# A change to a kernel

A Trainium2 kernel in raw Bass. Each change is traced through the code before it is run; then its result is given, and at the end why.

## The inputs

From the reference program:

~~~python
kernel_name = 'mk_sandwich_d1_jaxref_r4_667b44'
~~~

The reference program's inputs, by name, type and shape:

~~~text
L0_attn_x: float32 [2, 2048, 256]
L0_attn_Wq: float32 [1024, 256]
L0_attn_Wk: float32 [1024, 256]
L0_attn_Wv: float32 [1024, 256]
L0_attn_Wa: float32 [1024, 256]
L0_attn_ba: float32 [1024]
L0_attn_Wb: float32 [16, 256]
L0_attn_bb: float32 [16]
L0_attn_Wg: float32 [16, 256]
L0_attn_bg: float32 [16]
L0_attn_WaR: float32 [1024, 256]
L0_attn_baR: float32 [1024]
L0_attn_Wo: float32 [256, 1024]
L0_attn_ln_w: float32 [256]
L0_attn_ln_b: float32 [256]
L0_ffn_router_w: float32 [64, 256]
L0_ffn_e_bias: float32 [64]
L0_ffn_Wg: float32 [64, 256, 128]
L0_ffn_Wu: float32 [64, 256, 128]
L0_ffn_Wd: float32 [64, 128, 256]
L0_ffn_SWg: float32 [256, 256]
L0_ffn_SWu: float32 [256, 256]
L0_ffn_SWd: float32 [256, 256]
~~~

## The kernel

This version passes the check below. Parts that the changes do not touch are left out, as marked.

~~~python
import collections
from contextlib import ExitStack
import concourse.bass as bass
from concourse import mybir
ALU = mybir.AluOpType
ACT = mybir.ActivationFunctionType
F32 = mybir.dt.float32
AX_X = mybir.AxisListType.X
P = 128
C = 64
NB = 6
NW = 2
Q = 32
EPS = 1e-5
K_TINY = 1e-24
STREAMS = [(0, 0), (0, 1), (1, 0), (1, 1)]
E = 64
G = 8
SCALE = 2.5
BIG = 3.0e38
TOP = 8
TILES = 320
TABLE = TILES * P + P
BLOCKS = 32
X_RING = 6
Y_RING = 3
ROW = 256 + 1
TAIL = 5600
# ... lines 29 to 35 stand in the diff
def order_of_jobs(n, chunks):
    front, route = n + 1 < chunks, n >= 1
    def two(kind):
        return [(kind, "0"), (kind, "1")]
    ends = [("A", f"{g}{h}") for g, h in STREAMS] * front
    if n < 0:
        return ends + two("V")
    jobs = [("XT", "")] * front + two("KS") + two("a") * front + two("KR") + two("r") * front + [("BG", "")] * front
    jobs += [("RT", "")] + [("PQ", str(i)) for i in range(4)] + two("k") * front + [("RL", "")] + two("RQ")
    jobs += [("KT", f"{g}{h}") for g in range(2) for h in range(2)] + two("q") * front + [("SG", "")]
    jobs += two("Z") + two("X") + two("PR") + two("U") + two("SU") + two("NS") * front + two("O") + [("SD", "")]
    jobs += two("W") + two("RU") + ends + [("RK", "")] * route + [("OUT", "")] + two("V") * front
    return jobs
class Order:
    def __init__(self, chunks):
        self.chunks = chunks
        self.engine, self.emptied, self.done, self.before = {}, {}, {}, {}
        for table, banks in ((SMALL, NB), (WIDE, NW)):
            mine = [(n, kind, kind + i) for n in range(-1, chunks) for kind, i in order_of_jobs(n, chunks) if kind in table]
            seen = collections.Counter()
            signalled = 0
            for p, (n, kind, name) in enumerate(mine):
                seen[table[kind]] += 1
                signalled += kind not in ("O", "PR")
                self.engine[n, name] = ("" if table is SMALL else "front_", table[kind])
                self.done[n, name] = (p, signalled)
                self.before[n, name] = (mine[p - banks][0], mine[p - banks][2]) if p >= banks else None
                self.emptied[n, name] = seen[table[kind]]
    def bank(self, t, n, name):
        p = self.done[n, name][0]
        return t.ps[p % NB] if self.engine[n, name][0] == "" else t.ps[NB + p % NW]
    def base(self, name, n):
        front, routed, ahead = min(n, self.chunks - 1), max(n - 1, 0), min(n, self.chunks - 2)
        return {"res_ready": ahead, "xhat_ready": ahead, "ln_var_ready": 2 * n + 2 * ahead, "plus_made": front,
                "queries_made": front, "coef_ready": 4 * front, "sel_ready": routed}[name]
def blank_before(n):
    return min(40 * n, TILES) if n < 2 else min(64 + 8 * n, TILES)
def wait_blank(eng, t, n):
    stored = sum(blank_before(m + 1) - blank_before(m) for m in range(n % 3, n + 1, 3))
    eng.wait_ge(t.sem[f"blank{n % 3}_stored"], 16 * stored)
def need(eng, t, name, value):
    if value > 0:
        eng.wait_ge(t.sem[name], value)
def wait_done(eng, t, o, n, name):
    eng.wait_ge(t.sem["front_mm" if o.engine[n, name][0] else "mm_done"], o.done[n, name][1])
def wait_emptied(eng, t, o, n, name):
    front, engine = o.engine[n, name]
    if engine == "out":
        eng.wait_ge(t.sem["out_emptied"], o.emptied[n, name])
    else:
        eng.wait_ge(t.sem["front_" + engine if front else engine + "_emptied"], o.emptied[n, name])
class Tensors:
    pass
def semaphores(nc, ctx, names):
    sems = {n: ctx.enter_context(nc.semaphore(n)) for n in names}
    return sems, [sems[n] for n in names]
def alloc_shared(nc, ctx):
    t = Tensors()
    def sb(name, shape, dtype=F32):
        return ctx.enter_context(nc.sbuf_tensor(name, shape, dtype))
    t.ident = sb("ident", [P, P])
    t.ps = [ctx.enter_context(nc.psum_tensor(f"bank{i}", [P, 512], F32)) for i in range(8)]
    names = ["consts_loaded", "x_loaded", "x_res_loaded",
             "mm_done", "front_mm", "dve_emptied", "act_emptied", "out_emptied", "front_dve", "front_act",
             "dve_link", "act_link", "ln_var_ready", "ln_guess_ready", "xhat_ready", "x2_made", "y_normed", "res_ready",
             "keys_squared", "norm_ready", "bg_exp_ready", "beta_ready", "key_ready",
             "coef_ready", "act_diag", "pool_diag", "restart_ready", "queries_made",
             "N_ready", "T_ready", "inv_s_ready", "inv_r_ready", "B_ready", "BR_ready", "PR_done", "O_begun", "O_done",
             "scan_done", "log_ready", "dec_ready", "plus_made", "states_ready", "pool_link", "xf_ready",
             "x2_stored", "sh_stored", "sh_ready", "sel_ready", "rec_ready",
             "late_loaded", "zeros_stored", "tiny_ready",
             "sh_sig_ready", "sh_h_ready", "tab_stored", "tab_loaded", "tab_ready", "blank0_stored", "blank1_stored", "blank2_stored",
             "w_loaded", "xT_done", "gu_done", "hT_done", "y_done", "xT_ready", "sig_ready", "h_ready", "hT_ready", "y_ready",
             "sig_link", "h_link", "y_stored0", "y_stored1", "y_stored2", "gathered0", "gathered1", "pair_added",
             "sh_loaded0", "sh_loaded1", "x2_loaded", "fin_link", "fin_var", "fin_guess", "fin_done", "out_stored0", "out_stored1"]
    names += [f"scattered{k}" for k in range(TOP)]
    names += [f"row_loaded{i}" for i in range(X_RING)]
    t.sem, t.sems = semaphores(nc, ctx, names)
    return t
def alloc_tail(nc, ctx, t):
    def sb(name, shape, dtype=F32):
        return ctx.enter_context(nc.sbuf_tensor(name, shape, dtype))
    t.tiny = sb("tiny", [P, 3])
    t.places = sb("places", [P, BLOCKS * TOP], I32)
    t.order_i, t.tab_i = sb("order_i", [P, 3], I32), sb("tab_i", [P, 3], I32)
    t.tail = sb("tail", [P, TAIL])
    take = carve(t.tail, TAIL)
    t.x_res, t.y = take(256), take(256)
    t.xrow = [take(ROW), take(ROW)]
    t.stats, t.mv, t.ln_tmp = (take(4 * n).rearrange("p (i n) -> p i n", n=n) for n in (6, 2, 2))
    t.xfs = take(2 * P).rearrange("p (k n) -> p k n", n=P)
    t.shg, t.shu, t.shd = (take(512).rearrange("p (k n) -> p k n", n=256) for i in range(3))
    t.sh_sig, t.sh_h, t.sh_y = take(2 * P), take(2 * P), take(256)
    t.upper, t.ones_sq = take(P), take(P)
    t.rw = take(2 * E).rearrange("p (k n) -> p k n", n=E)
    (t.sel, t.sel_sum, t.place, t.score, t.sfc, t.work, t.page_at, t.room, t.page_top, t.total, t.rank, t.fresh,
     t.shift, pages0, pages1) = (take(E) for i in range(15))
    t.pages = [pages0, pages1]
    t.place8 = take(TOP)
    t.e_bias, t.top = take(E), take(E).rearrange("p (g n) -> p g n", n=8)
    t.gsum, t.gtop, t.grep, t.gmask = (take(8) for i in range(4))
# ... lines 137 to 140 left out
def alloc_attention(nc, ctx, t):
# ... lines 142 to 150 left out
    t.eye = sb("eye", [P, C])
# ... lines 152 to 157 left out
    t.S, t.R = sb("S", [P, 16, C]), sb("R", [P, 16, C])
# ... lines 159 to 182 left out
    t.kT = [sb("kT_s", [P, 16, C]), sb("kT_r", [P, 16, C])]
    t.B, t.U = sb("B", [P, 16, C]), sb("U", [P, 16, C])
# ... lines 185 to 205 left out
def blk(ap):
    return ap.rearrange("p (u n) -> p u n", n=C)
# ... lines 208 to 211 left out
def route_scores(nc, t, link):
    link(nc.vector.tensor_scalar(t.score[:], t.score[:], 1.0, None, ALU.add))
    link(nc.vector.reciprocal(t.score[:], t.score[:]))
    link(nc.vector.tensor_tensor(t.sfc[:], t.score[:], t.e_bias[:], ALU.add))
# ... lines 216 to 218 left out
    link(nc.vector.tensor_tensor(t.gsum[:], t.top[:, :, 0], t.top[:, :, 1], ALU.add))
# ... lines 220 to 226 left out
def route_best(nc, t, link):
# ... lines 228 to 230 left out
    nc.vector.tensor_tensor(t.sel_sum[:], t.sel_sum[:], t.sel[:], ALU.add).then_inc(t.sem["sel_ready"], 1)
def route_weights(nc, t, link, row):
    link(nc.vector.tensor_tensor(t.work[:], t.sel[:], t.score[:], ALU.mult))
    link(nc.vector.tensor_reduce(t.wsum[:, 0:1], t.work[:], AX_X, ALU.add))
    link(nc.vector.tensor_scalar(t.wsum[:, 1:2], t.wsum[:, 0:1], 1e-20, 1.0 / SCALE, ALU.add, ALU.mult))
    link(nc.vector.reciprocal(row[:, 256:257], t.wsum[:, 1:2]))
def route_pages(nc, t, link, ps, n):
    before, after = t.pages[(n + 1) % 2], t.pages[n % 2]
    link(nc.vector.tensor_copy(t.total[:], ps[:, E:2 * E]))
    nc.vector.tensor_tensor(t.rank[:], ps[:, 0:E], t.total[:], ALU.add)
    link(nc.vector.tensor_tensor(t.fresh[:], t.total[:], t.room[:], ALU.is_gt))
    link(nc.vector.tensor_tensor_scan(after[:], t.ones_sq[:, 0:E], t.fresh[:], before[:, E - 1:E], ALU.mult, ALU.add))
# ... lines 243 to 245 left out
    nc.vector.tensor_tensor(t.rank[:], t.rank[:], t.page_at[:], ALU.add)
    link(nc.vector.tensor_tensor(t.place[:], t.place[:], t.shift[:], ALU.mult))
    nc.vector.tensor_tensor(t.shift[:], t.shift[:], t.fresh[:], ALU.mult)
    link(nc.vector.tensor_tensor(t.place[:], t.place[:], t.rank[:], ALU.add))
    nc.vector.scalar_tensor_tensor(out=t.room[:], in0=t.fresh[:], scalar=float(P), in1=t.room[:],
                                   op0=ALU.mult, op1=ALU.add)
    link(nc.vector.scalar_tensor_tensor(out=t.place[:], in0=t.place[:], scalar=1.0, in1=t.sel[:],
                                        op0=ALU.add, op1=ALU.mult))
    link(nc.vector.tensor_tensor(t.page_at[:], t.page_at[:], t.shift[:], ALU.add))
    nc.vector.scalar_tensor_tensor(out=t.page_top[:], in0=t.page_at[:], scalar=float(P), in1=t.room[:],
                                   op0=ALU.add, op1=ALU.add)
def count_pages(nc, t, n, link):
    link(nc.vector.tensor_tensor(t.page_hit[:], over(t.pages[n % 2][:], 3), bc(t.tile_of[:], E), ALU.is_le))
    return nc.vector.tensor_tensor(t.page_seen[:], t.page_seen[:], t.page_hit[:], ALU.add)
# ... lines 260 to 266 left out
def wait_scattered(eng, t, count, which=range(TOP)):
    for k in which:
        eng.wait_ge(t.sem[f"scattered{k}"], 16 * count)
# ... lines 270 to 276 left out
def shared_up(nc, t, ps):
    for w, at in ((t.shg, 0), (t.shu, 256)):
        for half in range(2):
            for kt in range(2):
                mm = nc.tensor.matmul(ps[:, at + P * half:at + P * half + P], w[:, kt, P * half:P * half + P],
                                      t.xfs[:, kt, :], start=(kt == 0), stop=(kt == 1))
    return mm
def shared_down(nc, t, ps):
    for half in range(2):
        mm = nc.tensor.matmul(ps[:, 0:256], t.sh_h[:, P * half:P * half + P], t.shd[:, half, :],
                              start=(half == 0), stop=(half == 1))
# ... lines 288 to 293 left out
def invert_steps(nc, t, link, begin, end):
    s = t.tri
    for k in range(begin, end):
        rest = Q - 1 - k
        if k == 1:
            link(nc.vector.scalar_tensor_tensor(out=s[:, 0, 2:Q], in0=s[:, 1, 2:Q], scalar=s[:, 0, 1:2], in1=s[:, 0, 2:Q],
                                                op0=ALU.mult, op1=ALU.add))
        elif k == Q - 2:
            link(nc.vector.scalar_tensor_tensor(out=s[:, 0:k, Q - 1], in0=s[:, 0:k, k], scalar=s[:, k, Q - 1:Q],
                                                in1=s[:, 0:k, Q - 1], op0=ALU.mult, op1=ALU.add))
        else:
            step = t.step[:, 0:k * rest].rearrange("p (c i) -> p c i", i=rest)
            link(nc.vector.tensor_tensor(step, s[:, 0:k, k:k + 1].broadcast_to([P, k, rest]), over(s[:, k, k + 1:Q], k), ALU.mult))
            link(nc.vector.tensor_tensor(s[:, 0:k, k + 1:Q], s[:, 0:k, k + 1:Q], step, ALU.add))
# ... lines 308 to 310 left out
        mm = nc.tensor.matmul(ps[:, 256 * m:256 * m + 256], t.ones_pair[:, :],
                              squares[:, 512 * i + 256 * m:512 * i + 256 * m + 256], start=True, stop=True)
# ... lines 313 to 330 left out
def row_coefficients(nc, t, beta):
    for g, h in STREAMS:
        half = slice(8 * h, 8 * h + 8)
        nc.gpsimd.tensor_tensor(t.L[g][:, half, :], bc(beta[:, g, half], C), over(t.neg_strict[:], 8),
                                ALU.mult).then_inc(t.sem["coef_ready"], 1)
def attention(nc, t, chunks, X, d):
    o = Order(chunks)
    with nc.Block() as block:
        half = [slice(8 * h, 8 * h + 8) for h in range(2)]
# ... lines 340 to 371 left out
        def _(pe):
# ... lines 373 to 395 left out
            def crossed(n, name, pairs):
                banks = [begin(n, f"{name}0"), begin(n, f"{name}1")]
                for ins in four(banks, odd_unit, pairs):
                    ins.then_inc(t.sem["mm_done"], 1)
# ... lines 400 to 407 left out
            def units(n, name, h, pairs):
                products(begin(n, name), h, pairs).then_inc(t.sem["mm_done"], 1)
            def of(x):
                return lambda r, u: x[r, u, :]
            def projection(n, name, w, i):
# ... lines 413 to 418 left out
                mm.then_inc(t.sem["front_mm"], 1)
            def triangles(n):
                need(pe, t, "plus_made", o.base("plus_made", n + 1))
                for g in range(2):
                    crossed(n, f"A{g}", [(of(t.kplus[g]), of(t.kminus[g]))])
            def values(n):
                for h in range(2):
# ... lines 426 to 434 left out
                    mm.then_inc(t.sem["mm_done"], 1)
            triangles(-1)
            values(-1)
            for n in range(chunks):
                front, route, ahead = flags(n)
                if front:
# ... lines 441 to 444 left out
                    mm.then_inc(t.sem["front_mm"], 1)
                need(pe, t, "states_ready", 2 * n - 1)
                crossed(n, "KS", [(of(t.kplus[0]), of(t.S))])
# ... lines 448 to 451 left out
                need(pe, t, "states_ready", 2 * n)
                crossed(n, "KR", [(of(t.kplus[1]), of(t.R))])
                if front:
# ... lines 455 to 457 left out
                    gate_matmuls(nc, t, ps).then_inc(t.sem["front_mm"], 1)
# ... lines 459 to 462 left out
                mm.then_inc(t.sem["front_mm"], 1)
                need(pe, t, "queries_made", o.base("queries_made", n))
                for i in range(4):
# ... lines 466 to 472 left out
                    mm.then_inc(t.sem["mm_done"], 1)
# ... lines 474 to 480 left out
                mm.then_inc(t.sem["front_mm"], 1)
                for h in range(2):
                    units(n, f"RQ{h}", h, [(of(t.kminus[1]), of(t.rqplus))])
                for g in range(2):
                    for h in range(2):
                        units(n, f"KT{g}{h}", h, [(of(t.kminus[g]), lambda r, u: t.eye[r, :])])
                if front:
                    for i in range(2):
                        projection(n, f"q{i}", t.wq, i)
                ps = begin(n, "SG")
                shared_up(nc, t, ps).then_inc(t.sem["front_mm"], 1)
                pe.wait_ge(t.sem["N_ready"], n + 1)
                for g in range(2):
                    ps = begin(n, f"Z{g}")
                    for u in range(16):
                        for j in range(2):
                            top, low = slice(C * j, C * j + Q), slice(C * j + Q, C * j + C)
                            mm = nc.tensor.matmul(ps[top, Q * u:Q * u + Q], t.L[g][low, u, 0:Q], t.N[low, 16 * g + u, :],
                                                  start=True, stop=True)
                    mm.then_inc(t.sem["mm_done"], 1)
                pe.wait_ge(t.sem["T_ready"], n + 1)
                for g in range(2):
                    wait_emptied(pe, t, o, n, f"Z{g}")
                    ps = begin(n, f"X{g}")
                    for u in range(16):
                        for j in range(2):
                            top = slice(C * j, C * j + Q)
                            mm = nc.tensor.matmul(ps[top, Q * u:Q * u + Q], t.T[top, 16 * g + u, :],
                                                  t.Z[top, 16 * g + u, :], start=True, stop=True)
                    mm.then_inc(t.sem["mm_done"], 1)
                PR = [begin(n, "PR0"), begin(n, "PR1")]
                four(PR, odd_unit, [(lambda r, u: t.pq[r, 0, u, :], of(t.S))], last=False, whole=True)
                pe.wait_ge(t.sem["B_ready"], n + 1)
                wait_emptied(pe, t, o, n, "X0")
                pe.wait_ge(t.sem["inv_s_ready"], n + 1)
                crossed(n, "U", [(of(t.inv[0]), of(t.B))])
                wait_emptied(pe, t, o, n, "U1")
# ... lines 518 to 524 stand in the diff
                        ps = begin(n, f"NS{i}")
                        norm_matmul(nc, t, ps, i).then_inc(t.sem["front_mm"], 1)
                O = [begin(n, "O0"), begin(n, "O1")]
                ins = four(O, pair_unit, [(of(t.S), lambda r, u: t.pq[r, 1, u, :]), (of(t.R), of(t.rqplus)),
                                          (of(t.U), lambda r, u: t.pqT[r, u, 1, :])], last=False, whole=True)
                ins[1].then_inc(t.sem["O_begun"], 1)
                ps = begin(n, "SD")
                wait_emptied(pe, t, o, n, "SG")
                shared_down(nc, t, ps).then_inc(t.sem["front_mm"], 1)
                wait_emptied(pe, t, o, n, "X1")
                pe.wait_ge(t.sem["inv_r_ready"], n + 1)
                pe.wait_ge(t.sem["BR_ready"], 2 * n + 2)
                crossed(n, "W", [(of(t.inv[1]), of(t.BR))])
                wait_emptied(pe, t, o, n, "W1")
# ... lines 539 to 545 stand in the diff
                    ps = begin(n, "RK")
                    pe.wait_ge(t.sem["sel_ready"], o.base("sel_ready", n + 1))
                    rank_matmuls(nc, t, ps).then_inc(t.sem["front_mm"], 1)
                ps = begin(n, "OUT")
                for h in range(2):
                    wait_emptied(pe, t, o, n, f"O{h}")
                for hp in range(8):
                    both = t.V[:, 2 * hp:2 * hp + 2, :].rearrange("p b n -> p (b n)")
                    mm = nc.tensor.matmul(ps[:, 0:256], both, t.wo[:, hp, :], start=(hp == 0), stop=(hp == 7))
                mm.then_inc(t.sem["mm_done"], 1)
                if front:
                    values(n)
        @block.vector
        def _(dve):
            links = [0]
            def link(ins):
                links[0] += 1
                ins.then_inc(t.sem["dve_link"], 1)
                dve.wait_ge(t.sem["dve_link"], links[0])
            def mm(n, name):
                wait_done(dve, t, o, n, name)
                return o.bank(t, n, name)
            def ln_stats(i, src):
                link(nc.vector.bn_stats(t.stats[:, i, :], src))
                nc.vector.bn_aggr(t.mv[:, i, :], t.stats[:, i, :]).then_inc(t.sem["ln_var_ready"], 1)
            def masked(n):
                dve.wait_ge(t.sem["coef_ready"], o.base("coef_ready", n + 1))
                for g, h in STREAMS:
                    ps = mm(n, f"A{g}{h}")
                    nc.vector.tensor_tensor(even_odd(t.L[g], h), blk(ps[:, :]), even_odd(t.L[g], h),
                                            ALU.mult).then_inc(t.sem["dve_emptied"], 1)
            def running_sum(n, gate):
                dve.wait_ge(t.sem["log_ready"], 2 * n + gate + 1)
                nc.vector.tensor_tensor_scan(t.c[:, gate, :, :].rearrange("p u n -> p (u n)"), t.restart[:],
                                             t.z[:, gate, :], 0.0, ALU.mult, ALU.add).then_inc(t.sem["scan_done"], 1)
            masked(-1)
            for n in range(chunks):
# ... lines 583 to 591 left out
                nc.vector.tensor_tensor(t.y[:], t.x_res[:], t.y[:], ALU.add).then_inc(t.sem["x2_made"], 1)
# ... lines 593 to 599 left out
                for h in range(2):
                    ps = mm(n, f"KS{h}")
                    nc.vector.tensor_tensor(even_odd(t.B, h), even_odd(t.V, h), blk(ps[:, :]),
                                            ALU.subtract).then_inc(t.sem["dve_emptied"], 1)
                wait_emptied(dve, t, o, n, "KS1")
                nc.vector.tensor_tensor(t.B[:], t.B[:], bc(t.beta[n % 2][:, 0, :], C), ALU.mult).then_inc(t.sem["B_ready"], 1)
# ... lines 606 to 610 left out
                for i in range(4):
                    ps = mm(n, f"PQ{i}")
                    nc.vector.tensor_tensor(t.pqT[:, 4 * i:4 * i + 4, :, :].rearrange("p u g n -> p u (g n)"),
                                            ps[:, :].rearrange("p (u n) -> p u n", n=2 * C),
                                            over(t.pq_mask[:].rearrange("p g n -> p (g n)"), 4),
                                            ALU.mult).then_inc(t.sem["dve_emptied"], 1)
                invert_steps(nc, t, link, 15, 20)
                for h in range(2):
                    ps = mm(n, f"RQ{h}")
                    nc.vector.tensor_tensor(t.rqT[:, half[h], :], blk(ps[:, :]), over(t.pq_mask[:, 1, :], 8),
                                            ALU.mult).then_inc(t.sem["dve_emptied"], 1)
# ... lines 622 to 624 left out
                nc.vector.transpose(t.T[:].rearrange("p n c -> p c n"), t.tri[:]).then_inc(t.sem["T_ready"], 1)
                if front:
                    wait_done(dve, t, o, n, "KT11")
                    running_sum(n, 0)
                    running_sum(n, 1)
                dve.wait_ge(t.sem["sh_sig_ready"], n + 1)
                shared_hidden_on_vector(nc, t, link, mm(n, "SG")).then_inc(t.sem["front_dve"], 1)
                if route:
                    wait_emptied(dve, t, o, n, "RL")
                    route_scores(nc, t, link)
                    route_groups(nc, t, link)
                    route_best(nc, t, link)
                for h in range(2):
                    r, rest = even_odd(t.BR, h), even_odd(t.KRt, h)
                    dve.wait_ge(t.sem["PR_done"], 2 * n + h + 1)
                    ps = o.bank(t, n, f"PR{h}")
                    nc.vector.tensor_tensor(r, even_odd(t.V, h), blk(ps[:, :]),
                                            ALU.subtract).then_inc(t.sem["dve_emptied"], 1)
                    wait_emptied(dve, t, o, n, f"PR{h}")
                    link(nc.vector.tensor_scalar(r, r, -1.0, 1.0, ALU.max, ALU.min))
                    wait_emptied(dve, t, o, n, "KR1")
                    link(nc.vector.tensor_tensor(r, r, rest, ALU.subtract))
                    nc.vector.tensor_tensor(r, r, bc(t.beta[n % 2][:, 1, h:16:2], C), ALU.mult).then_inc(t.sem["BR_ready"], 1)
                if route:
                    dve.wait_ge(t.sem["sel_ready"], o.base("sel_ready", n + 1))
                    route_weights(nc, t, link, t.xrow[n % 2])
                if front:
                    keys = t.k[:].rearrange("p u n -> p (u n)")
                    dve.wait_ge(t.sem["norm_ready"], n + 1)
                    link(nc.vector.tensor_tensor(keys, keys, t.tri[:].rearrange("p c i -> p (c i)"), ALU.mult))
                    dve.wait_ge(t.sem["dec_ready"], 2 * n + 2)
                    c2 = t.c[:].rearrange("p g u n -> p g (u n)")
                    nc.vector.tensor_tensor(c2, over(keys, 2), c2, ALU.mult)
                    nc.vector.tensor_tensor(t.kplus_both[:], over(keys, 2), t.z[:], ALU.mult).then_inc(t.sem["plus_made"], 1)
# ... lines 659 to 677 stand in the diff
                    route_pages(nc, t, link, mm(n, "RK"), n)
                    dve.sem_inc(t.sem["front_dve"], 1)
                ps = mm(n, "OUT")
                dve.wait_ge(t.sem["x2_stored"], 16 * n + 16)
                nc.vector.tensor_tensor(t.y[:], ps[:, 0:256], t.res[n % 3][:], ALU.add).then_inc(t.sem["dve_emptied"], 1)
                if route:
                    if n >= 2:
                        wait_scattered(dve, t, n - 1)
                    route_record(nc, t, link, n)
                    count_pages(nc, t, n, link)
                wait_emptied(dve, t, o, n, "OUT")
        @block.scalar
        def _(act):
            links = [0]
            def link(ins):
                links[0] += 1
                ins.then_inc(t.sem["act_link"], 1)
                act.wait_ge(t.sem["act_link"], links[0])
            def mm(n, name):
                wait_done(act, t, o, n, name)
                return o.bank(t, n, name)
            def empty(n, name, dst):
                ps = mm(n, name)
                nc.scalar.copy(dst, blk(ps[:, :])).then_inc(t.sem["act_emptied"], 1)
            def front_copy(n, name, dst):
                ps = mm(n, name)
                nc.scalar.copy(dst, blk(ps[:, :])).then_inc(t.sem["front_act"], 1)
            def layer_norm(i, order, dst, src):
                tmp = t.ln_tmp[:, i, :]
                act.wait_ge(t.sem["ln_var_ready"], order)
                nc.scalar.activation(tmp[:, 0:1], t.mv[:, i, 0:1], ACT.Copy, scale=-1.0)
                link(nc.scalar.activation(tmp[:, 1:2], t.mv[:, i, 1:2], ACT.Ln, bias=t.tiny[:, 2:3]))
                link(nc.scalar.activation(tmp[:, 1:2], tmp[:, 1:2], ACT.Exp, scale=-0.5))
                link(nc.scalar.activation(tmp[:, 0:1], tmp[:, 0:1], ACT.Copy, scale=tmp[:, 1:2]))
                return nc.scalar.activation(dst, src, ACT.Identity, bias=tmp[:, 0:1], scale=tmp[:, 1:2])
            def diagonal(n, g):
                wait_emptied(act, t, o, n, f"A{g}1")
                for q in (0, 2):
                    r = slice(Q * q, Q * q + Q)
                    ins = nc.scalar.copy(t.D[r, 16 * g:16 * g + 16, :], t.L[g][r, :, 0:Q])
                ins.then_inc(t.sem["act_diag"], 1)
            def exp_gate(n, gate):
                for i in range(2):
                    ps = mm(n, f"{'ar'[gate]}{i}")
                    for m in range(4):
                        hp = 4 * i + m
                        ins = nc.scalar.activation(t.z[:, gate, P * hp:P * hp + P], ps[:, P * m:P * m + P], ACT.Exp,
                                                   bias=t.neg_bias[:, gate, hp:hp + 1], scale=-1.0)
                    ins.then_inc(t.sem["front_act"], 1)
            def log_gate(n, gate):
                wait_emptied(act, t, o, n, f"{'ar'[gate]}1")
                nc.scalar.activation(t.z[:, gate, :], t.z[:, gate, :], ACT.Ln, bias=1.0).then_inc(t.sem["log_ready"], 1)
            def decays(n, gate):
                act.wait_ge(t.sem["scan_done"], 2 * n + gate + 1)
                link(nc.scalar.activation(t.dec[:, gate, :, :], t.c[:, gate, :, :], ACT.Exp, scale=-1.0))
                nc.scalar.activation(t.c[:, gate, :, :], t.c[:, gate, :, :], ACT.Exp).then_inc(t.sem["dec_ready"], 1)
            def empty_values(n):
# ... lines 735 to 746 stand in the diff
            for n in range(chunks):
                front, route, ahead = flags(n)
                norms = o.base("ln_var_ready", n)
                need(act, t, "queries_made", o.base("queries_made", n))
                layer_norm(2, norms + 1, t.y[:, :], t.y[:, :]).then_inc(t.sem["y_normed"], 1)
                if front:
                    ps = mm(n, "XT")
                    for kt in range(2):
                        ins = nc.scalar.activation(t.xnT[:, kt, :], ps[:, P * kt:P * kt + P], ACT.Identity,
                                                   bias=t.lnb[:, kt:kt + 1], scale=t.lnw[:, kt:kt + 1])
                    ins.then_inc(t.sem["front_act"], 1)
                layer_norm(3, norms + 2, t.xrow[n % 2][:, 0:256], t.y[:, :]).then_inc(t.sem["xf_ready"], 1)
                if ahead:
                    layer_norm(0, norms + 3, t.res[(n + 2) % 3][:, :], t.x_new[:, :]).then_inc(t.sem["res_ready"], 1)
                if front:
                    exp_gate(n, 0)
                for h in range(2):
                    empty(n, f"KR{h}", even_odd(t.KRt, h))
                if front:
                    exp_gate(n, 1)
                    gate_exp(nc, t, mm(n, "BG")).then_inc(t.sem["front_act"], 1)
                    wait_emptied(act, t, o, n, "BG")
                    link(nc.scalar.activation(t.bgz[:], t.bgz[:], ACT.Ln, bias=1.0))
                    nc.scalar.activation(t.beta[(n + 1) % 2][:], t.bgz[:], ACT.Exp, scale=-1.0).then_inc(t.sem["beta_ready"], 1)
                    log_gate(n, 0)
                ps = mm(n, "RT")
                nc.scalar.copy(t.xfs[:], ps[:, 0:2 * P].rearrange("p (k n) -> p k n", n=P)).then_inc(t.sem["front_act"], 1)
                if ahead:
                    layer_norm(1, norms + 4, t.xhat[:, :], t.res[(n + 2) % 3][:, :]).then_inc(t.sem["xhat_ready"], 1)
                if front:
                    front_copy(n, "k0", t.k[:, half[0], :])
                    front_copy(n, "k1", t.k[:, half[1], :])
                    log_gate(n, 1)
                ps = mm(n, "RL")
                nc.scalar.activation(t.score[:], ps[:, 0:E], ACT.Exp, scale=-1.0).then_inc(t.sem["front_act"], 1)
                for g in range(2):
                    for h in range(2):
                        empty(n, f"KT{g}{h}", t.kT[g][:, half[h], :])
                if front:
                    front_copy(n, "q0", t.q[:, half[0], :])
                    front_copy(n, "q1", t.q[:, half[1], :])
# ... lines 788 to 794 left out
                inverse_diagonal(0)
                inverse_diagonal(1)
                for g in range(2):
                    ps = mm(n, f"Z{g}")
                    for j in range(2):
                        r = slice(C * j, C * j + Q)
                        ins = nc.scalar.copy(t.Z[r, 16 * g:16 * g + 16, :], ps[r, :].rearrange("p (u n) -> p u n", n=Q))
                    ins.then_inc(t.sem["act_emptied"], 1)
                inverse_diagonal(2)
                inverse_diagonal(3).then_inc(t.sem["inv_s_ready"], 1)
                for g in range(2):
                    ps = mm(n, f"X{g}")
                    for j in range(2):
                        r = slice(C * j, C * j + Q)
                        ins = nc.scalar.copy(t.inv[g][r, :, Q:2 * Q], ps[r, :].rearrange("p (u n) -> p u n", n=Q))
                    ins.then_inc(t.sem["act_emptied"], 1)
                if front:
                    tri = t.tri[:].rearrange("p c i -> p (c i)")
                    act.wait_ge(t.sem["T_ready"], n + 1)
                    wait_emptied(act, t, o, n, "k1")
                    nc.scalar.activation(tri, t.k[:].rearrange("p u n -> p (u n)"),
                                         ACT.Square).then_inc(t.sem["keys_squared"], 1)
                for h in range(2):
                    empty(n, f"U{h}", even_odd(t.U, h))
                if front:
                    decays(n, 0)
                    decays(n, 1)
                    for i in range(2):
                        ps = mm(n, f"NS{i}")
                        nc.scalar.activation(tri[:, 512 * i:512 * i + 512], ps[:, :], ACT.Relu,
                                             bias=t.tiny[:, 0:1]).then_inc(t.sem["front_act"], 1)
                    wait_emptied(act, t, o, n, "NS1")
                    key_norms(nc, t, link, tri)
                ps = mm(n, "SD")
                need(act, t, "sh_stored", 16 * n)
                nc.scalar.copy(t.sh_y[:], ps[:, 0:256]).then_inc(t.sem["front_act"], 1)
                wait_emptied(act, t, o, n, "SD")
                act.sem_inc(t.sem["sh_ready"], 1)
                for h in range(2):
                    empty(n, f"W{h}", even_odd(t.B, h))
                for h in range(2):
                    act.wait_ge(t.sem["O_done"], 2 * n + h + 1)
                    nc.scalar.copy(by_pair(t.V[:], h), o.bank(t, n, f"O{h}")[:, :].rearrange("p (a b n) -> p a b n", b=2, n=C)).then_inc(t.sem["out_emptied"], 1)
                decay_state(n, 0, t.S)
                if front:
                    diagonal(n, 0)
                    diagonal(n, 1)
                decay_state(n, 1, t.R)
                if front:
                    empty_values(n)
        @block.gpsimd
        def _(pool):
            def diagonal(n):
                for g in range(2):
                    wait_emptied(pool, t, o, n, f"A{g}1")
                    for q in (1, 3):
                        r = slice(Q * q, Q * q + Q)
                        ins = nc.gpsimd.tensor_copy(t.D[r, 16 * g:16 * g + 16, :], t.L[g][r, :, Q:2 * Q])
                    ins.then_inc(t.sem["pool_diag"], 1)
                pool.wait_ge(t.sem["pool_diag"], 2 * n + 4)
            diagonal(-1)
            for n in range(chunks):
                front, route, ahead = flags(n)
                if n >= 2:
                    pool.wait_ge(t.sem["rec_ready"], n - 1)
                    for m in range(max(n - 1, 0) if n > 2 else 0, n):
                        wait_blank(pool, t, m)
                    scatter_row(nc, t, d.table, t.xrow[(n - 1) % 2], n - 1, 0)
                    scatter_row(nc, t, d.table, t.xrow[(n - 1) % 2], n - 1, 1)
                    pool.wait_ge(t.sem["x2_made"], n + 1)
                    scatter_row(nc, t, d.table, t.xrow[(n - 1) % 2], n - 1, 2)
                    pool.wait_ge(t.sem["xf_ready"], n + 1)
                    scatter_row(nc, t, d.table, t.xrow[(n - 1) % 2], n - 1, 3)
                    pool.wait_ge(t.sem["B_ready"], n + 1)
                    scatter_row(nc, t, d.table, t.xrow[(n - 1) % 2], n - 1, 4)
                    wait_scattered(pool, t, n - 1, range(5))
                pool.wait_ge(t.sem["N_ready"], n + 1)
                for q in range(4):
                    r = slice(Q * q, Q * q + Q)
                    ins = nc.gpsimd.tensor_copy(t.inv[1][r, :, Q * (q % 2):Q * (q % 2) + Q], t.N[r, 16:32, :])
                ins.then_inc(t.sem["inv_r_ready"], 1)
                pool.wait_ge(t.sem["inv_r_ready"], n + 1)
# ... lines 877 to 880 left out
                if n >= 2:
# ... lines 882 to 885 left out
                    pool.wait_ge(t.sem["O_begun"], n + 1)
# ... lines 887 to 890 left out
def first_front(nc, t, X, d, consts, late):
    with nc.Block() as block:
        half = [slice(8 * h, 8 * h + 8) for h in range(2)]
# ... lines 894 to 907 left out
        def _(pool):
# ... lines 909 to 915 left out
            nc.gpsimd.memset(t.S[:], 0.0)
# ... lines 917 to 924 left out
            nc.gpsimd.memset(t.R[:], 0.0)
# ... lines 926 to 929 left out
            pool.wait_ge(t.sem["front_act"], 2)
# ... lines 931 to 942 left out
            pool.wait_ge(t.sem["front_act"], 3)
# ... lines 944 to 946 left out
        def _(dve):
# ... lines 948 to 954 left out
            for i, (src, dst) in enumerate(((t.x_new, t.res[0]), (t.res[0], t.xhat), (t.xrow[1], t.res[1]), (t.res[1], t.xhat))):
                if i == 3:
                    dve.wait_ge(t.sem["front_mm"], 1)
# ... lines 958 to 969 left out
            for gate in range(2):
                for i in range(2):
                    dve.wait_ge(t.sem["front_mm"], 1 + 2 * gate + i + 1)
                    nc.vector.tensor_tensor(
                        t.z[:, gate, 512 * i:512 * i + 512].rearrange("p (m n) -> p m n", n=P),
                        t.ps[2 * gate + i][:, :].rearrange("p (m n) -> p m n", n=P),
                        bc(t.gate_bias[:, gate, 4 * i:4 * i + 4], P), ALU.add).then_inc(t.sem["front_dve"], 1)
            dve.wait_ge(t.sem["restart_ready"], 1)
            for gate in range(2):
                dve.wait_ge(t.sem["log_ready"], gate + 1)
                nc.vector.tensor_tensor_scan(t.c[:, gate, :, :].rearrange("p u n -> p (u n)"), t.restart[:],
                                             t.z[:, gate, :], 0.0, ALU.mult, ALU.add).then_inc(t.sem["scan_done"], 1)
            dve.wait_ge(t.sem["front_mm"], 10)
            dve.wait_ge(t.sem["bg_exp_ready"], 1)
            link(nc.vector.tensor_scalar(t.beta[0][:], t.bgz[:], 1.0, None, ALU.add))
# ... lines 985 to 991 left out
        def _(pe):
# ... lines 993 to 996 left out
            mm.then_inc(t.sem["front_mm"], 1)
            pe.wait_ge(t.sem["front_act"], 1)
            for f, w in enumerate((t.wa, t.war, t.wk)):
                for i in range(2):
# ... lines 1001 to 1005 left out
                    mm.then_inc(t.sem["front_mm"], 1)
            for i in range(2):
# ... lines 1008 to 1012 left out
                mm.then_inc(t.sem["front_mm"], 1)
            pe.wait_ge(t.sem["late_loaded"], 16 * len(late))
            pe.wait_ge(t.sem["front_dve"], 4)
            gate_matmuls(nc, t, t.ps[2]).then_inc(t.sem["front_mm"], 1)
            pe.wait_ge(t.sem["keys_squared"], 1)
            for i in range(2):
                norm_matmul(nc, t, t.ps[i], i).then_inc(t.sem["front_mm"], 1)
        @block.scalar
        def _(act):
# ... lines 1022 to 1036 left out
            act.wait_ge(t.sem["front_mm"], 1)
# ... lines 1038 to 1040 left out
            ins.then_inc(t.sem["front_act"], 1)
            ln_guess(3)
            for gate in range(2):
                act.wait_ge(t.sem["front_dve"], 2 * gate + 2)
                link(nc.scalar.activation(t.z[:, gate, :], t.z[:, gate, :], ACT.Exp, scale=-1.0))
                nc.scalar.activation(t.z[:, gate, :], t.z[:, gate, :], ACT.Ln, bias=1.0).then_inc(t.sem["log_ready"], 1)
            for h in range(2):
                act.wait_ge(t.sem["front_mm"], 5 + h + 1)
                ins = nc.scalar.copy(t.k[:, half[h], :], blk(t.ps[4 + h][:, :]))
            ins.then_inc(t.sem["front_act"], 1)
            for h in range(2):
                act.wait_ge(t.sem["front_mm"], 7 + h + 1)
                ins = nc.scalar.copy(t.q[:, half[h], :], blk(t.ps[6 + h][:, :]))
            ins.then_inc(t.sem["front_act"], 1)
# ... lines 1055 to 1058 left out
            act.wait_ge(t.sem["front_mm"], 10)
# ... lines 1060 to 1062 left out
            for i in range(2):
                act.wait_ge(t.sem["front_mm"], 11 + i)
# ... lines 1065 to 1067 left out
def last_tile(nc, t, d, chunks):
    before, row = t.xrow[(chunks - 1) % 2], t.xrow[chunks % 2]
    with nc.Block() as block:
# ... lines 1071 to 1075 left out
        def _(dve):
# ... lines 1077 to 1088 left out
            nc.vector.tensor_tensor(t.y[:], t.x_res[:], t.y[:], ALU.add).then_inc(t.sem["x2_made"], 1)
            dve.wait_ge(t.sem["x2_made"], 1)
            layernorm(3, 2, row[:, 0:256], t.y[:, :]).then_inc(t.sem["xf_ready"], 1)
            dve.wait_ge(t.sem["front_act"], 2)
# ... lines 1093 to 1097 left out
            dve.wait_ge(t.sem["front_mm"], 4)
# ... lines 1099 to 1102 left out
            link(nc.vector.tensor_reduce(t.page_order[:], t.page_seen[:], AX_X, ALU.add))
# ... lines 1104 to 1108 left out
        def _(act):
# ... lines 1110 to 1122 left out
            act.wait_ge(t.sem["front_mm"], 1)
            nc.scalar.copy(t.xfs[:], t.ps[0][:, 0:2 * P].rearrange("p (k n) -> p k n", n=P)).then_inc(
                t.sem["front_act"], 1)
            act.wait_ge(t.sem["front_mm"], 2)
            nc.scalar.activation(t.score[:], t.ps[1][:, 0:E], ACT.Exp, scale=-1.0).then_inc(t.sem["front_act"], 1)
            act.wait_ge(t.sem["front_mm"], 3)
# ... lines 1129 to 1133 left out
            act.wait_ge(t.sem["front_mm"], 5)
# ... lines 1135 to 1142 left out
        def _(pe):
# ... lines 1144 to 1146 left out
            mm.then_inc(t.sem["front_mm"], 1)
            pe.wait_ge(t.sem["front_act"], 1)
            for kt in range(2):
                mm = nc.tensor.matmul(t.ps[1][:, 0:E], t.xfs[:, kt, :], t.rw[:, kt, :], start=(kt == 0), stop=(kt == 1))
            mm.then_inc(t.sem["front_mm"], 1)
            shared_up(nc, t, t.ps[3]).then_inc(t.sem["front_mm"], 1)
            pe.wait_ge(t.sem["sel_ready"], 1)
            rank_matmuls(nc, t, t.ps[2]).then_inc(t.sem["front_mm"], 1)
            pe.wait_ge(t.sem["sh_h_ready"], 1)
            shared_down(nc, t, t.ps[5]).then_inc(t.sem["front_mm"], 1)
# ... lines 1157 to 1165 left out
def experts(nc, t, d, out):
# ... lines 1167 to 1173 left out
    with nc.Block() as block:
# ... lines 1175 to 1306 left out
        def _(dve):
# ... lines 1308 to 1328 left out
            def add_pair(b, p):
# ... lines 1330 to 1332 left out
                link(nc.vector.tensor_tensor(term, term, other, ALU.add))
                if p == 0:
                    dve.wait_ge(t.sem[f"sh_loaded{b % 2}"], 16 * (b // 2 + 1))
                nc.vector.tensor_tensor(total, total, term, ALU.add).then_inc(t.sem["pair_added"], 1)
# ... lines 1337 to 1340 left out
            def output(b):
# ... lines 1342 to 1346 left out
                nc.vector.tensor_tensor(total, total, t.x2_row, ALU.add).then_inc(t.sem["fin_done"], 1)
# ... lines 1348 to 1375 left out
def program(nc, a, out):
# ... lines 1377 to 1386 left out
    with ExitStack() as whole:
        t = alloc_shared(nc, whole)
        alloc_tail(nc, whole, t)
        with ExitStack() as ctx:
# ... lines 1391 to 1394 left out
            late = [(t.wv[:], a["wv"]), (t.wo[:], a["wo"]), (t.wbg[:], a["wbg"]),
                    (t.eye[:], a["eye"]), (t.neg_strict[:], a["neg_strict"]), (t.ones_pair[:], a["ones_pair"]),
# ... lines 1397 to 1408 left out
def layouts(np, d):
# ... lines 1410 to 1445 left out
    a["ident"] = np.eye(P, dtype=np.float32)
    a["eye"] = two(r == c)
    a["neg_strict"] = -two(r > c)
    a["ones_pair"] = np.kron(np.eye(2), np.ones((C, C))).astype(np.float32)
# ... lines 1450 to 1465 left out
~~~

## The check

Each version is built for the chip and then run in the instruction-level simulator with its race detector on. The run must end, and the outputs must be finite and agree with the reference within bounds. A version can fail by a data race, a semaphore race, a deadlock, NaN or inf, wrong values, a read of memory that it has not written, or a refusal by the build. The simulator fills memory that was never written with NaN and refuses most reads of bytes that still belong to an earlier tile.

## Change 1, to the kernel above

~~~diff
--- before.py
+++ after.py
@@ -29,7 +29,7 @@
 PACK = 2 * 257 + 256
 I32 = mybir.dt.int32
 SMALL = {"V": "act", "KT": "act", "A": "dve", "PQ": "dve", "RQ": "dve", "Z": "act", "X": "act",
-         "KS": "dve", "KR": "act", "U": "act", "PR": "dve", "W": "act", "O": "out", "SU": "dve", "RU": "dve",
+         "KS": "dve", "KR": "act", "U": "act", "PR": "dve", "W": "act", "O": "out", "SU": "act", "RU": "act",
          "OUT": "dve"}
 WIDE = {"XT": "act", "a": "act", "r": "act", "BG": "act", "RT": "act", "k": "act", "RL": "act", "q": "act",
         "SG": "dve", "NS": "act", "SD": "act", "RK": "dve"}
@@ -518,7 +518,7 @@
                 for ins in four(PR, odd_unit, [(lambda r, u: t.pqT[r, u, 0, :], of(t.U))], first=False, whole=True):
                     ins.then_inc(t.sem["PR_done"], 1)
                 for h in range(2):
-                    units(n, f"SU{h}", h, [(of(t.kT[0]), of(t.U))])
+                    units(n, f"SU{h}", h, [(of(t.kT[0]), of(t.U)), (lambda r, u: t.eye[r, :], of(t.S))])
                 if front:
                     pe.wait_ge(t.sem["keys_squared"], n + 1)
                     for i in range(2):
@@ -539,7 +539,7 @@
                 for ins in four(O, pair_unit, [(of(t.B), of(t.rqT))], first=False, whole=True):
                     ins.then_inc(t.sem["O_done"], 1)
                 for h in range(2):
-                    units(n, f"RU{h}", h, [(of(t.kT[1]), of(t.B))])
+                    units(n, f"RU{h}", h, [(of(t.kT[1]), of(t.B)), (lambda r, u: t.eye[r, :], of(t.R))])
                 if front:
                     triangles(n)
                 if route:
@@ -659,19 +659,11 @@
                     nc.vector.tensor_tensor(t.pq[:, 0, :, 1:C], t.k[:, :, 1:C], t.dec[:, 0, :, 0:C - 1], ALU.mult)
                     nc.vector.tensor_copy(t.pq[:, 0, :, 0:1], t.k[:, :, 0:1])
                 dve.wait_ge(t.sem["O_begun"], n + 1)
-                for h in range(2):
-                    ps = mm(n, f"SU{h}")
-                    nc.vector.tensor_tensor(t.S[:, half[h], :], blk(ps[:, :]), t.S[:, half[h], :],
-                                            ALU.add).then_inc(t.sem["dve_emptied"], 1)
                 if front:
                     wait_emptied(dve, t, o, n, "q1")
                     nc.vector.tensor_tensor(t.pq[:, 1, :, :], t.q[:], t.dec[:, 0, :, :], ALU.mult)
                     nc.vector.tensor_tensor(t.rqplus[:], t.q[:], t.dec[:, 1, :, :], ALU.mult)
                     nc.vector.tensor_copy(t.dec_end[(n + 1) % 2][:], t.dec[:, :, :, C - 1]).then_inc(t.sem["queries_made"], 1)
-                for h in range(2):
-                    ps = mm(n, f"RU{h}")
-                    nc.vector.tensor_tensor(t.R[:, half[h], :], blk(ps[:, :]), t.R[:, half[h], :],
-                                            ALU.add).then_inc(t.sem["dve_emptied"], 1)
                 if front:
                     masked(n)
                 if route:
@@ -735,12 +727,15 @@
                 for h in range(2):
                     empty(n, f"V{h}", t.V[:, half[h], :])
             def decay_state(n, g, state):
+                act.wait_ge(t.sem["O_begun"], n + 1)
                 for h in range(2):
-                    wait_emptied(act, t, o, n, f"{'SR'[g]}U{h}")
+                    ps = mm(n, f"{'SR'[g]}U{h}")
                     for u in range(8 * h, 8 * h + 8):
-                        ins = nc.scalar.activation(state[:, u, :], state[:, u, :], ACT.Copy,
+                        ins = nc.scalar.activation(state[:, u, :], ps[:, C * (u % 8):C * (u % 8) + C], ACT.Copy,
                                                    scale=t.dec_end[n % 2][:, g, u:u + 1])
-                ins.then_inc(t.sem["states_ready"], 1)
+                    ins.then_inc(t.sem["act_emptied"], 1)
+                wait_emptied(act, t, o, n, f"{'SR'[g]}U1")
+                act.sem_inc(t.sem["states_ready"], 1)
             empty_values(-1)
             diagonal(-1, 0)
             diagonal(-1, 1)
~~~

### Trace

1. The hunks, in the diff's order.
- `SMALL`: "SU" and "RU" go from "dve" to "act". This alters every number that `Order` forms for `act_emptied` and `dve_emptied`.
- `units(n, f"SU{h}", ...)`: a second product, `t.eye[r, :]` with `t.S`, into the same bank.
- `units(n, f"RU{h}", ...)`: the same with `t.R`.
- Vector block: the two loops that added SU into `t.S` and RU into `t.R` go, with their `mm` waits and their four `dve_emptied` increments.
- `decay_state` on the scalar engine: a wait on `O_begun`, a read of the SU/RU bank in place of `state`, an `act_emptied` increment per half, a wait on that, and `act.sem_inc` of `states_ready`.

2. Operands of the new product. `t.eye` is `[P, C]` F32, loaded through `late`; `KT` already multiplies by `t.eye[r, :]`. A matmul gives lhsT.T @ rhs, so eye.T @ S[r, u, :] is S for that 64-row half. The body of `products` is left out, so its start/stop handling of two pairs is not visible; it does take a list. The ScalarE read of PSUM with a `[P, 1]` scale and an SBUF output is legal by the Trainium skill's PSUM page (ScalarE reads any dtype from PSUM). The slice `C * (u % 8)` runs 0, 64, ..., 448, and ends at 512, inside the bank.

3. Does PE read a settled `t.S`? The last writer is `decay_state(n-1, 0)`, which raises `states_ready` to 2n-1; PE does `need(pe, t, "states_ready", 2 * n - 1)` before KS, well before SU. R is the second increment, 2n, awaited before KR. For n = 0 the memsets of `first_front` supply both. This closes.

4. Is ACT's overwrite of `t.S` behind every reader? The readers on PE are KS, PR, SU and the first part of O. `act.wait_ge(t.sem["O_begun"], n + 1)` covers O, and `mm(n, "SU0")` covers the half being written. Matmuls complete in program order by the Trainium skill's PSUM page, so KS and PR are covered as well. R has the readers KR, O and RU, covered the same way.

5. Removed Vector waits. `mm(n, "RU1")` stood before `masked(n)`; `masked` itself waits for `A`, whose signals on `mm_done` follow RU's in the order of jobs. The writes of `t.pq[:, 1]` and `t.rqplus` stay behind `O_begun`, and that is the point where PE has read both. `t.dec_end[(n + 1) % 2]` is a different buffer from the one ACT reads at n. It is next rewritten in iteration n+1 after `O_begun` of n+1, which PE reaches only after `states_ready` 2n+2. No hazard comes out of the removal.

6. Counts on `dve_emptied`. The jobs left on "dve" are, per chunk, KS, PQ, RQ, PR, A, OUT. The Vector program empties KS0, KS1, PQ0-3, RQ0-1, PR0-1, then `masked`, then OUT: the same order. These counts agree.

7. Counts on `act_emptied`. `emptied[n, name]` is the place of the job among its engine's jobs in the order of `order_of_jobs`. The jobs on "act" run there as V, then KR, KT, Z, X, U, SU, W, RU, V. The numbers through chunk 0:
- V0, V1 of n = -1: 1, 2.
- KR0, KR1: 3, 4. KT00..KT11: 5 to 8.
- Z0, Z1: 9, 10. X0, X1: 11, 12.
- U0, U1: 13, 14.
- SU0, SU1: 15, 16.
- W0, W1: 17, 18.
- RU0, RU1: 19, 20.

Before the change SU was not in this list, so W1 had the number 16.

8. Does the scalar program empty in that order? It does V, KR, KT, Z, X and U, reaching 14. Then come the NS and SD parts (other semaphores), then `empty(n, f"W{h}", even_odd(t.B, h))`, which takes the count to 15 and 16. SU is emptied only in `decay_state(n, 0, t.S)`, further down. So W comes before SU in the program and after it in the numbering.

9. Does the swapped order matter, given a plain counter? Between W and `decay_state` ACT has `act.wait_ge(t.sem["O_done"], 2 * n + h + 1)`. `O_done` comes from PE in `four(O, pair_unit, [(of(t.B), of(t.rqT))], ...)`, which follows `wait_emptied(pe, t, o, n, "W1")`. For n = 0 that wait is `act_emptied` >= 18.
ACT stands at 16 and waits for `O_done` >= 1. PE waits for 18 and has not issued the matmuls that raise `O_done`. The two missing increments are SU0 and SU1, behind ACT's wait. No other engine increments `act_emptied` in the printed lines. This is a cycle.

10. Is that point reached? The places in the SMALL ring for chunk 0 are A 0-3, V 4-5, KS 6-7, KR 8-9, PQ 10-13, RQ 14-15, KT 16-19, Z 20-21, X 22-23, PR 24-25, U 26-27, SU 28-29, O 30-31, W 32-33. W0 needs place 26 (U0) and W1 place 27 (U1) emptied, numbers 13 and 14, which ACT has given. SU0 needs X0, place 22; O0 needs PR0, place 24. The earlier waits `Z{g}`, `X0`, `U1` and `X1` have numbers up to 14, all before SU in both orders. So PE runs through `crossed(n, "W", ...)` and stops at the W1 wait.

11. Other places. Vector goes on to `masked(0)` or, if that is not run, `mm(0, "OUT")`, and waits for PE. RU's emptying at 19 and 20 is in order after SU, but is never reached. No write to unowned memory or unordered access comes before the stop in the printed lines.

12. Weighing. The dataflow of the new accumulation holds up (steps 2 to 5). The fault is the renumbering: with SU on "act", the number of W1 counts two emptyings that ACT does only after `O_done`. It is met in chunk 0 on every schedule, whatever the timing. The forecast is a deadlock: PE waiting for `act_emptied` >= 18 against ACT waiting for `O_done`.

Verdict before the run: it deadlocks (chance of passing: 2 in 100).

### Result

The version deadlocked.

~~~text
DeadlockException: Deadlock detected!
simulate(): machine quiescent with 50 timeline(s) still parked — deadlock:
  core 0 I-1847: parked on SemWait { wait: SyncWait { sync_type: semaphore, id: 106, ant_name: Some("act_emptied"), wait_mode: sem_ge_imm, wait_value: Some(18), wait_reg: None }, receive_overhead_ns: 29 }
  core 0 I-32112: parked on SemWait { wait: SyncWait { sync_type: semaphore, id: 103, ant_name: Some("mm_done"), wait_mode: sem_ge_imm, wait_value: Some(33), wait_reg: None }, receive_overhead_ns: 7 }
[cut]
~~~

## Why change 1 failed

Another version passed the same check. Against the failing version:

~~~diff
--- before.py
+++ after.py
@@ -29,7 +29,7 @@
 PACK = 2 * 257 + 256
 I32 = mybir.dt.int32
 SMALL = {"V": "act", "KT": "act", "A": "dve", "PQ": "dve", "RQ": "dve", "Z": "act", "X": "act",
-         "KS": "dve", "KR": "act", "U": "act", "PR": "dve", "W": "act", "O": "out", "SU": "act", "RU": "act",
+         "KS": "dve", "KR": "act", "U": "act", "PR": "dve", "W": "act", "O": "out", "SU": "state", "RU": "state",
          "OUT": "dve"}
 WIDE = {"XT": "act", "a": "act", "r": "act", "BG": "act", "RT": "act", "k": "act", "RL": "act", "q": "act",
         "SG": "dve", "NS": "act", "SD": "act", "RK": "dve"}
@@ -80,8 +80,8 @@
     eng.wait_ge(t.sem["front_mm" if o.engine[n, name][0] else "mm_done"], o.done[n, name][1])
 def wait_emptied(eng, t, o, n, name):
     front, engine = o.engine[n, name]
-    if engine == "out":
-        eng.wait_ge(t.sem["out_emptied"], o.emptied[n, name])
+    if engine in ("out", "state"):
+        eng.wait_ge(t.sem[engine + "_emptied"], o.emptied[n, name])
     else:
         eng.wait_ge(t.sem["front_" + engine if front else engine + "_emptied"], o.emptied[n, name])
 class Tensors:
@@ -96,7 +96,7 @@
     t.ident = sb("ident", [P, P])
     t.ps = [ctx.enter_context(nc.psum_tensor(f"bank{i}", [P, 512], F32)) for i in range(8)]
     names = ["consts_loaded", "x_loaded", "x_res_loaded",
-             "mm_done", "front_mm", "dve_emptied", "act_emptied", "out_emptied", "front_dve", "front_act",
+             "mm_done", "front_mm", "dve_emptied", "act_emptied", "out_emptied", "state_emptied", "front_dve", "front_act",
              "dve_link", "act_link", "ln_var_ready", "ln_guess_ready", "xhat_ready", "x2_made", "y_normed", "res_ready",
              "keys_squared", "norm_ready", "bg_exp_ready", "beta_ready", "key_ready",
              "coef_ready", "act_diag", "pool_diag", "restart_ready", "queries_made",
@@ -733,7 +733,7 @@
                     for u in range(8 * h, 8 * h + 8):
                         ins = nc.scalar.activation(state[:, u, :], ps[:, C * (u % 8):C * (u % 8) + C], ACT.Copy,
                                                    scale=t.dec_end[n % 2][:, g, u:u + 1])
-                    ins.then_inc(t.sem["act_emptied"], 1)
+                    ins.then_inc(t.sem["state_emptied"], 1)
                 wait_emptied(act, t, o, n, f"{'SR'[g]}U1")
                 act.sem_inc(t.sem["states_ready"], 1)
             empty_values(-1)
@@ -825,12 +825,12 @@
                 nc.scalar.copy(t.sh_y[:], ps[:, 0:256]).then_inc(t.sem["front_act"], 1)
                 wait_emptied(act, t, o, n, "SD")
                 act.sem_inc(t.sem["sh_ready"], 1)
+                decay_state(n, 0, t.S)
                 for h in range(2):
                     empty(n, f"W{h}", even_odd(t.B, h))
                 for h in range(2):
                     act.wait_ge(t.sem["O_done"], 2 * n + h + 1)
                     nc.scalar.copy(by_pair(t.V[:], h), o.bank(t, n, f"O{h}")[:, :].rearrange("p (a b n) -> p a b n", b=2, n=C)).then_inc(t.sem["out_emptied"], 1)
-                decay_state(n, 0, t.S)
                 if front:
                     diagonal(n, 0)
                     diagonal(n, 1)
~~~

The rule comes from the code. `o.emptied[n, name]` is a job's place among its engine's jobs in `order_of_jobs`, while `act_emptied` is one plain counter, so ACT must empty in that order.

With "SU" on "act", SU0 and SU1 of chunk 0 take 15 and 16, and W0 and W1 take 17 and 18. ACT empties W first and stands at 16. It then waits for `O_done`, with `decay_state(n, 0, t.S)` behind that wait. PE raises `O_done` only after `wait_emptied(pe, t, o, n, "W1")`. That is the parked `act_emptied` >= 18, so the pair is shut. The parked `mm_done` >= 33 fits A00 of chunk 0: 32 signals end with RU, so this is likely Vector in `masked(0)`, a follower.

In the starting kernel "SU" was "dve" and W1 had number 16, so the same ACT order was sound.

The repair cures it. "state" and `state_emptied` take SU and RU out of the `act_emptied` numbering, and the move of `decay_state(n, 0, t.S)` ahead of W restores job order. By the counts either part would break this cycle (each alone: not run).

A chip would hang too: the Trainium skill's page on debugging hangs names unsatisfiable semaphore waits as a cause, and these waits do not depend on timing.

The trace in hindsight. One remark is too wide: step 1 says that every number for `act_emptied` and `dve_emptied` alters, but those ahead of SU0 of chunk 0 (up to U1 at 14, and up to PR1 at 14) stay as they were, as step 7's own list shows; the verdict does not rest on it. Steps 7 to 9 decided it: the numbering puts SU at 15 and 16 and W1 at 18, while ACT stands at 16 before its `O_done` wait; the message prints 18. Step 10's places recount correctly: U0 is 26, W0 is 32, and the gap is the six banks of `NB`. The message also bears on step 11's open choice: 33 is the first A of chunk 0, so Vector is likely in `masked(0)` and not at OUT. Step 2 left the body of `products` unseen; the passing version keeps both two-pair calls, which supports that dataflow in the simulator only. The trace named no second fault.

To carry over. When a job moves to another engine's cumulative semaphore, renumber every job on that counter and compare the numbering order with the order in which that engine's program really increments, looking for waits that lie between.
